# A change to a kernel

A Trainium2 kernel in raw Bass. Each change is traced through the code before it is run; then its result is given, and at the end why.

## The inputs

The reference program's inputs, by name, type and shape:

~~~text
L0_attn_x: float32 [32, 256, 128]
L0_attn_Wq: float32 [128, 128]
L0_attn_Wk: float32 [128, 128]
L0_attn_Wv: float32 [128, 128]
L0_attn_gate_w: float32 [128, 128]
L0_attn_gate_b: float32 [128]
L0_attn_p_w: float32 [128, 128]
L0_attn_p_b: float32 [128]
L0_attn_out_w: float32 [128, 128]
L0_attn_out_b: float32 [128]
L0_attn_clock_w: float32 [128, 16]
L0_attn_clock_b: float32 [16]
L0_attn_ln1_g: float32 [128]
L0_attn_ln1_b: float32 [128]
L0_attn_ln2_g: float32 [128]
L0_attn_ln2_b: float32 [128]
L0_attn_mlp_w1: float32 [128, 512]
L0_attn_mlp_b1: float32 [512]
L0_attn_mlp_w2: float32 [512, 128]
L0_attn_mlp_b2: float32 [128]
L0_ffn_centroids: float32 [8, 128]
L0_ffn_ln_g: float32 [8, 128]
L0_ffn_ln_b: float32 [8, 128]
L0_ffn_w1: float32 [8, 128, 512]
L0_ffn_b1: float32 [8, 512]
L0_ffn_w2: float32 [8, 512, 128]
L0_ffn_b2: float32 [8, 128]
L1_attn_W_in: float32 [128, 256]
L1_attn_conv_w: float32 [256, 1, 4]
L1_attn_conv_b: float32 [256]
L1_attn_W_x: float32 [256, 40]
L1_attn_W_dt: float32 [8, 256]
L1_attn_b_dt: float32 [256]
L1_attn_A_log: float32 [256, 16]
L1_attn_D: float32 [256]
L1_attn_W_out: float32 [256, 128]
L1_ffn_cn_w1: float32 [128, 128]
L1_ffn_cn_b1: float32 [128]
L1_ffn_cn_w2: float32 [128, 64]
L1_ffn_cn_b2: float32 [64]
L1_ffn_cn_w3: float32 [64, 32]
L1_ffn_cn_b3: float32 [32]
L1_ffn_cn_w4: float32 [32, 1]
L1_ffn_cn_b4: float32 [1]
L1_ffn_gc_w1: float32 [128, 64]
L1_ffn_gc_b1: float32 [64]
L1_ffn_gc_w2: float32 [64, 32]
L1_ffn_gc_b2: float32 [32]
L1_ffn_gc_w3: float32 [32, 1]
L1_ffn_gc_b3: float32 [1]
L1_ffn_adaptive_range: float32 [1]
~~~

## The kernel

This version passes the check below. Parts that the changes do not touch are left out, as marked.

~~~python
from contextlib import ExitStack, contextmanager
from itertools import count
import numpy as np
import concourse.bass as bass
from concourse import mybir
fp32 = mybir.dt.float32
bf16 = mybir.dt.bfloat16
i32 = mybir.dt.int32
ALU = mybir.AluOpType
ACT = mybir.ActivationFunctionType
AX = mybir.AxisListType
P = 128
# ... lines 13 to 15 left out
STEP = 2 * T
# ... lines 17 to 21 left out
FC = F // P
# ... lines 23 to 27 left out
DI, NS, DR, TAPS = 256, 16, 8, 4
DHV = DI // P
# ... lines 30 to 34 left out
READ = 9 + 1 + 2
# ... lines 36 to 39 left out
SCAN_SEMS = """
            made cleared_pad x_loaded0 x_loaded1 a_t a_xt a_conv a_xc a_silu a_ssm a_dtr a_dt a_pre a_abs a_relu a_exp a_u1 a_log a_back a_lost a_soft
            b_br b_cr b_b b_c b_delta b_u v_in0 v_in1
            n_u n_d n_da n_dbx n_h n_hc n_skip n_y n_yt
# ... lines 44 to 57 left out
def program(nc, dram, out):
    ctx = ExitStack()
    with ctx:
# ... lines 61 to 70 left out
        def keep(name, shape, dtype=fp32):
            return ctx.enter_context(nc.sbuf_tensor(name, shape, dtype))
# ... lines 73 to 98 left out
        c["sel"] = layer0.enter_context(nc.sbuf_tensor("sel", [P, E * FC, P], bf16))
        at = 0
# ... lines 101 to 103 left out
        at = 0
# ... lines 105 to 107 left out
        at = 0
# ... lines 109 to 113 left out
        at = 0
# ... lines 115 to 117 left out
        psum = ctx.enter_context(nc.psum_tensor("bank", [P, 8 * 512], fp32))
# ... lines 119 to 134 left out
def attention(nc, dram, d, c, psum, banks):
    with ExitStack() as ctx:
# ... lines 137 to 204 left out
        first = sb("first", [P, TS])
# ... lines 206 to 218 left out
        of, before = (log[0:1, 0, n * ETILES:(n + 1) * ETILES] for n in range(2))
        hi = sb("p_hi", [E * FC, P], bf16)
        mid = sb("p_mid", [E * FC, P], bf16)
        spare, at = g.rearrange("p c t -> p (c t)"), [0]
# ... lines 223 to 244 left out
        def since(eng, sem, count):
            if not isinstance(count, int) or count > 0:
                eng.wait_ge(sem, count)
# ... lines 248 to 278 left out
        def pe_step(pe, k, half, p, ln, front, scores, late, mid, tail):
# ... lines 280 to 320 left out
            def back(i, u):
# ... lines 322 to 325 left out
            def bias(first, last):
                for e in range(first, last):
# ... lines 328 to 363 left out
            if late:
                back(2, k - 2)
# ... lines 366 to 401 left out
            if late:
                back(3, k - 2)
# ... lines 404 to 416 left out
            if scores:
                quad(2, k - 1, q)
                back(0, k - 1)
# ... lines 420 to 465 left out
            if scores:
                weigh(3, k - 1, q)
                quad(5, k - 1, q)
                back(1, k - 1)
# ... lines 470 to 620 left out
        def dve_step(dve, k, half, p, ln, front, scores, late, mid, tail):
# ... lines 622 to 785 left out
            if tail:
# ... lines 787 to 791 left out
                dve.tensor_reduce(first[:, :], hot_f[:, :, :], AX.X, ALU.max).then_inc(s["r_dve"], 1)
                dve.wait_ge(s["r_dve"], 9 * k - 23)
                dve.tensor_tensor(hot[:, :, :], hot_f[:, :, :], first[:, :].unsqueeze(2).to_broadcast([P, TS, E]),
# ... lines 795 to 891 left out
        def steps(eng, step, first, last):
            for k in range(first, last):
# ... lines 894 to 896 left out
        def pads(eng, first, last):
            for e in range(first, last):
# ... lines 899 to 1059 left out
        def _(pool):
# ... lines 1061 to 1072 left out
            pool.tensor_copy(c["sel"][:, :, :], c["sel_cols"].unsqueeze(2).to_broadcast([P, E * FC, P])).then_inc(s["p_pool"], 1)
# ... lines 1074 to 1081 left out
def experts(nc, d, c, banks, block, s):
# ... lines 1083 to 1085 left out
    with ExitStack() as ctx:
# ... lines 1087 to 1122 left out
        def _(pe):
            def expert_of(t):
                ex = pe.value_load(c["tile_col"][0:1, 1, bass.ds(t, 1)], min_val=0, max_val=(E - 1) * FC)
                return ex * P, c["sel"][:, bass.ds(ex, FC), :].rearrange("k a p -> k (a p)"), c["sel"][:, bass.ds(ex, 1), :].rearrange("k a p -> k (a p)")
            def turned(n, j, first):
                t = n * SLOTS + j
                pe.wait_ge(s["xn"], t + 1)
                if not (first and j < 2):
                    pe.wait_ge(s["xt_sb"], t - 1)
                pe.transpose(XB[j % 2][:, 0:P], xn[j % SLOTS][:, :], c["ident"]).then_inc(s["x_t"], 1)
            def up(n, j, first, col, rows, row):
                t, bank = n * SLOTS + j, HB[j % 2]
                if not (first and j < 2):
# ... lines 1136 to 1144 left out
            def down(n, j, first, col, rows, row):
                t, bank = n * SLOTS + j, YB[j % 2]
                if not (first and j < 2):
# ... lines 1148 to 1155 left out
            def one_pass(n, behind, first, last):
                for j in range(SLOTS):
                    weights = expert_of(n * SLOTS + j)
                    if not (last and j + 2 >= SLOTS):
                        turned(n, j + 2, first)
                    up(n, j, first, *weights)
                    if behind:
                        down(behind[0], behind[1], first and behind[1] < 2, *behind[2])
# ... lines 1164 to 1173 left out
        def _(pool):
            def copy(n, j, first):
                t = n * SLOTS + j
                col = pool.value_load(c["tile_col"][0:1, 0, bass.ds(t, 1)], min_val=0, max_val=(E - 1) * F)
                if not first:
# ... lines 1179 to 1250 left out
        def _(dve):
            def features(n, j, first):
                t = n * SLOTS + j
                if not (first and j < SLOTS):
# ... lines 1255 to 1276 left out
                        result(k - 1, SLOTS - 1, a, xa).then_inc(s["o_st"], 1)
                        dve.wait_ge(s["o_st"], k)
                        dve.memset(hold[:, 0:1], 0.0)
                        for i in range(SLOTS):
                            last = dve.bn_aggr(mv[:, i, :], stats[:, i, :])
                        last.then_inc(s["mv"], 1)
                    elif j and main:
                        result(k, j - 1, r, x)
                    if j == 1 and (norm or finish):
                        dve.wait_ge(s["rs"], k)
                        dve.scalar_tensor_tensor(nm[:, :], mv[:, 0:SLOTS, 0], -1.0, rs[:, 0:SLOTS], ALU.mult, ALU.mult).then_inc(s["nm"], 1)
                    if j == 1 and finish:
                        second(0)
                        second(1)
                    if j == 2 and finish:
                        second(2)
                        second(3).then_inc(s["xno"], 1)
                    if j == 3 and again:
                        dve.wait_ge(s["y2"], k - 1)
                        if finish:
                            dve.wait_ge(s["xno"], k - 2)
                        for i in range(SLOTS):
                            last = dve.bn_stats(stats2[:, i, :], yx[b][:, i, 0:D])
                        last.then_inc(s["y2_st"], 1)
                        dve.wait_ge(s["y2_st"], k - 1)
                        dve.memset(hold[:, 1:2], 0.0)
                        for i in range(SLOTS):
                            last = dve.bn_aggr(mv[:, SLOTS + i, :], stats2[:, i, :])
                        last.then_inc(s["mv2"], 1)
            dve.memset(mv[:, :, :], 1.0)
            features(0, 0, True)
            features(0, 1, True)
            steps(dve, one_pass)
def scan_layer(nc, d, c, psum, block, s, begin):
    with ExitStack() as ctx:
        RING, EARLY = 8, 5
        sb = lambda name, shape, dtype=fp32: ctx.enter_context(nc.sbuf_tensor(name, shape, dtype))
        two = lambda name, shape, dtype=fp32: [sb(f"{name}{n}", shape, dtype) for n in range(2)]
        xn = two("g_xn", [P, TS, D])
        xpad = sb("xpad", [P, 2, T + TAPS - 1])
        xc = sb("xc", [P, STEP])
        xv = two("xv", [P, DHV, STEP])
        dtr = sb("dtr", [DR, STEP])
        pre = sb("f_pre", [P, DHV, STEP])
        mag = sb("f_mag", [P, DHV, STEP])
        one_up = sb("f_one_up", [P, DHV, STEP])
        log = sb("f_log", [P, DHV, STEP])
        delta = two("delta", [P, DHV, STEP])
        u_in = two("u_in", [P, DHV, STEP])
        row_of = sb("row_of", [P, 32])
        sel = sb("sel_rows", [P, 4, P])
        w_mean = sb("w_out_mean", [P, DHV])
        xvs = two("xvs", [P, DHV, STEP])
        b_rep = two("b_rep", [P, STEP])
        c_rep = two("c_rep", [P, STEP])
        decay = [sb(f"decay{n}", [P, 2, 2, T]) for n in range(4)]
        h = [sb(f"h{n}", [P, 2, STEP]) for n in range(RING)]
        hc = [sb(f"hc{n}", [P, 2, STEP]) for n in range(RING)]
        yt = two("yt", [P, DHV, STEP])
        u_wide = sb("u_wide", [P, 2, STEP])
        drive_0 = sb("drive_0", [P, 2, STEP])
        y2r = sb("w_y2", [P, TS, D])
        ob = sb("w_ob", [P, TS, D])
        on = sb("w_on", [P, TS, D])
        y3 = sb("w_y3", [P, TS, D])
        square = sb("w_square", [P, TS, D])
        ssq = sb("w_ssq", [P, TS])
        ln_w = sb("w_ln", [P, TS])
        rs_w = sb("w_rstd", [P, TS])
        BD = [psum[:, 2 * n * 512:(2 * n + 2) * 512] for n in range(2)]
        DL, Y, G = [psum[:, n * 512:(n + 1) * 512] for n in (4, 5)], psum[:, 6 * 512:7 * 512], psum[:, 7 * 512:8 * 512]
        x_loaded, v_in = ([s[f"{n}{i}"] for i in range(2)] for n in ("x_loaded", "v_in"))
        seq = lambda t: t.rearrange("p (b t) -> p b t", b=2)
        flat = lambda t: t.rearrange("p f t -> p (f t)")
        pair_of = lambda t: t.rearrange("p (i t) -> p i t", i=2)
        rows = lambda ap, at, lo=0: ap[bass.ds(at, STEP), lo:lo + D].rearrange("(j p) d -> p j d", p=P)
        w_x = c["w_x"].rearrange("p (f m) -> p f m", f=DHV)
        w_out = c["w_out"].rearrange("p (f m) -> p f m", f=DHV)
        def since(eng, sem, count):
            if not isinstance(count, int) or count > 0:
# ... lines 1357 to 1362 stand in the diff
                for n in range(NS):
                    yield (None if n % 2 else NS - 3 + n // 2), () if n in (1, 2) else (n,)
            elif k == 2:
                for n in range(NS - EARLY):
                    yield EARLY + n, range(n * NS // (NS - EARLY), (n + 1) * NS // (NS - EARLY))
            else:
                for n in range(NS):
                    yield n, (n,)
        def group(n):
            n %= NS
            return n // 8, (n % 8) // 2, 2 * (n % 2)
        def sp_step(sp, k, half, p, a, b, states, o, fin):
            reg = lambda v: v if isinstance(v, int) else sp.snap(v)
            q = 1 - p
            here, one_back, out_here = (reg(v) for v in (k - 1, k - 2, k * 32 - 32))
            if a and not (isinstance(k, int) and k == PAIRS - 1):
                since(sp, s["a_t"], reg(k * 1))
                sp.dma_start(xn[q][:, :, :], rows(d["yx"], reg(k * STEP + STEP), D)).then_inc(x_loaded[q], 16)
            if b:
                sp.wait_ge(s["a_silu"], reg(k * 1))
                since(sp, s["n_skip"], reg(k * 2 - 4))
                sp.dma_start(xvs[q][:, :, :], xv[q][:, :, :]).then_inc(v_in[q], 16)
            if fin:
                sp.wait_ge(s["w_y3"], reg(k - 3))
                sp.dma_start(rows(d["y3"], reg(k * STEP - 4 * STEP)), y3[:, :, :]).then_inc(s["w_stored"], 16)
            if o:
                since(sp, s["w_y3"], reg(k - 3))
                sp.dma_start(y2r[:, :, :], rows(d["yx"], reg(k * STEP - 3 * STEP))).then_inc(s["w_y2_loaded"], 16)
            if b and k >= 2:
                sp.wait_ge(s["b_u"], here)
                for i in range(2):
                    sp.dma_start(d["u_rep"][DR * i:DR * i + DR, :], u_in[q][32 * i:32 * i + DR, 0, :]).then_inc(s["d_out"], 16)
                sp.wait_ge(s["d_out"], out_here)
                since(sp, s["n_first"], one_back)
                for i in range(2):
                    sp.dma_start(u_wide[:, i, :],
                                 d["u_rep"][DR * i:DR * i + DR, :].unsqueeze(0).to_broadcast([NS, DR, STEP])).then_inc(s["d_in"], 16)
        def pe_step(pe, k, half, p, a, b, states, o, fin):
            q, u = 1 - p, k - 2
            first = u * NS
            def u_row(n):
                if n % NS == 0 and first + n or not (states if n < NS else b):
                    return
                if first + n in (0, NS // 2):
# ... lines 1407 to 1417 stand in the diff
                if not (states if n < NS else b):
                    return
                if first + n in (0, NS // 2):
                    pe.wait_ge(s["z_delta"], 1 if first + n == 0 else 2)
                elif n == NS:
                    pe.wait_ge(s["b_delta"], k - 1)
                hf, r, st = group(n)
                for i in range(2):
                    at = 32 * (st + i)
                    since(pe, s["n_da"], 2 * first + (2 * n + i - 1))
                    pe.matmul(DL[i], sel[at:at + 32, r, :], delta[p if n < NS else q][at:at + 32, hf, :],
                              start=True, stop=True, tile_position=(at, 0)).then_inc(s["n_d"], 1)
            def y_quad(i):
                if not (o if i < 0 else states):
                    return
                hf, r = (i % 8) // 4, i % 4
                if r == 0:
                    since(pe, s["n_yt"], 2 * u + hf)
                    pe.wait_ge(v_in[p], 16 * half)
                    pe.matmul(Y, c["skip_diag"][:, hf, :], xvs[p][:, hf, :], start=True, stop=False, skip_group_check=True).then_inc(s["n_skip"], 1)
                pe.wait_ge(s["n_hc"], first + 2 * i + 2)
                for st in range(4):
                    last = pe.matmul(Y[32 * st:32 * st + 32, :], c["y_sel"][:, r, :], hc[(2 * i + st // 2) % RING][:, st % 2, :],
                                     start=False, stop=r == 3, tile_position=(0, 32 * st), skip_group_check=True)
                last.then_inc(s["n_y"], 1)
            def conv(hf, taps):
                for tap in taps:
                    last = pe.matmul(seq(G), c["w_conv"][:, tap, hf * P:(hf + 1) * P], xpad[:, :, tap:tap + T],
                                     start=tap == 0, stop=tap == TAPS - 1)
                if taps[-1] == TAPS - 1:
                    last.then_inc(s["a_conv"], 1)
            def projected(which, sem):
                for hf in range(DHV):
                    last = pe.matmul(G, c["w_bc"][:, which, hf, :], xv[q][:, hf, :], start=hf == 0, stop=hf == DHV - 1)
                last.then_inc(sem, 1)
            def item(n):
                if n == 0 and a:
                    pe.wait_ge(x_loaded[p], 16 * half + 16)
                    if k == 1:
                        pe.wait_ge(s["b_c"], 1)
                    if isinstance(k, int) and k < 4:
                        since(pe, s["a_pre"], 2 * k)
                    else:
                        pe.wait_ge(s["w_ob"], k - 3)
                    for j in range(TS):
                        last = pe.transpose(G[:, j * P:(j + 1) * P], xn[p][:, j, :], c["ident"])
                    last.then_inc(s["a_t"], 1)
                elif n == 1 and b:
                    if k == 1:
                        pe.wait_ge(s["a_pre"], 2)
                    elif a:
                        pe.wait_ge(s["a_xt"], k + 1)
                    else:
                        pe.wait_ge(s["w_ob"], k - 3)
                    projected(0, s["b_br"])
                elif n == 2 and b:
                    pe.wait_ge(s["b_b"], k)
                    projected(1, s["b_cr"])
                elif n == 3 and a:
                    pe.wait_ge(s["a_xt"], k + 1)
                    if b:
                        pe.wait_ge(s["b_c"], k)
                    conv(0, (0, 1))
                elif n == 4 and a:
                    conv(0, (2, 3))
                elif n == 6 and a:
                    pe.wait_ge(s["a_xc"], k + 1)
                    conv(1, (0, 1))
                elif n == 7 and a:
                    conv(1, (2,))
                elif n == 8 and a:
                    conv(1, (3,))
                elif n == 10 and a:
                    pe.wait_ge(s["a_silu"], k + 1)
                    for hf in range(DHV):
                        last = pe.matmul(G[0:DR, :], w_x[:, hf, 2 * NS:2 * NS + DR], xv[p][:, hf, :], start=hf == 0, stop=hf == DHV - 1)
                    last.then_inc(s["a_ssm"], 1)
                elif n in (12, 13) and a:
                    hf = n - 12
                    if hf:
# ... lines 1498 to 1522 left out
        def act_step(act, k, half, p, a, b, states, o, fin):
            q, u = 1 - p, k - 2
            first = u * NS
            def decays(n):
                if not (states if n < NS else b):
                    return
                since(act, s["n_h"], first + n - 3)
                hf, r, st = group(n)
                for i in range(2):
                    g = 4 * (st + i) + r
                    act.wait_ge(s["n_d"], 2 * first + (2 * n + i + 1))
# ... lines 1534 to 1551 left out
            def item(n):
# ... lines 1553 to 1559 left out
                if n == 1 and b:
                    act.wait_ge(s["b_br"], k)
                    since(act, s["n_dbx"], driven(k - 3, NS - 1) if k >= 3 else 0)
# ... lines 1563 to 1565 left out
                    act.wait_ge(s["w_ob"], k - 3)
                    for j in range(TS):
                        last = act.activation(square[:, j, :], ob[:, j, :], ACT.Square, accum_out=ssq[:, j:j + 1])
                    last.then_inc(s["w_sq"], 1)
                if n == 2 and fin:
                    act.wait_ge(s["w_sq"], k - 3)
                    act.activation(ln_w[:, :], ssq[:, :], ACT.Ln, bias=EPS, scale=1.0 / D).then_inc(s["w_ln"], 1)
                    act.wait_ge(s["w_ln"], k - 3)
                    act.activation(rs_w[:, :], ln_w[:, :], ACT.Exp, scale=-0.5).then_inc(s["w_rs"], 1)
                if n == 4 and o:
                    states_out(1, k - 3, q)
                if n == 2 and b:
                    act.wait_ge(s["b_cr"], k)
                    since(act, s["n_hc"], NS * k - 2 * NS)
                    act.activation(c_rep[q][:, :], G, ACT.Copy).then_inc(s["b_c"], 1)
                if n == 3 and fin:
                    act.wait_ge(s["w_rs"], k - 3)
                    since(act, s["w_y3"], k - 4)
                    for j in range(TS):
                        last = act.activation(on[:, j, :], ob[:, j, :], ACT.Identity, scale=rs_w[:, j:j + 1])
                    last.then_inc(s["w_on"], 1)
                if n == 5 and a:
                    act.wait_ge(s["a_conv"], 2 * k + 1)
                    act.activation(xc[:, :], G, ACT.Copy).then_inc(s["a_xc"], 1)
                if n == 8 and a:
                    act.wait_ge(s["a_xc"], k + 1)
                    since(act, v_in[p], 16 * half)
                    if k == 2:
                        act.wait_ge(s["z_u"], 2)
                    since(act, s["b_u"], k - 2)
                    act.activation(xv[p][:, 0, :], xc[:, :], ACT.Silu, bias=c["conv_b"][:, 0:1])
                    act.wait_ge(s["a_conv"], 2 * k + 2)
                    act.activation(xv[p][:, 1, :], G, ACT.Silu, bias=c["conv_b"][:, 1:2]).then_inc(s["a_silu"], 1)
                    act.preload_act_table_set(EXP_LN)
                if n == 11 and a:
                    act.wait_ge(s["a_ssm"], k + 1)
                    act.activation(dtr[:, :], G[0:DR, :], ACT.Copy).then_inc(s["a_dtr"], 1)
                if n == 12 and states:
                    states_out(0, u, p)
                if n in (12, 13) and a:
                    hf = n - 12
                    act.wait_ge(s["a_dt"], 2 * k + (hf + 1))
                    if hf == 0:
                        if k == 1:
                            act.wait_ge(s["z_delta"], 2)
                        since(act, s["b_delta"], k - 1)
                    act.activation(pre[:, hf, :], G, ACT.Identity, bias=c["b_dt"][:, hf:hf + 1]).then_inc(s["a_pre"], 1)
                    if k == 0:
                        if hf == 0:
                            softplus(0, 0)
                        else:
                            softplus(0, 1)
                            softplus(1, 0)
                            softplus(1, 1)
                if n == 13 and a and k:
                    act.wait_ge(s["a_pre"], 2 * k + 2)
                    act.activation(mag[:, :, :], pre[:, :, :], ACT.Abs).then_inc(s["a_abs"], 1)
                if n == 15 and o:
                    act.wait_ge(s["w_proj"], k - 2)
                    since(act, s["w_on"], k - 3)
                    act.activation(ob.rearrange("p j d -> p (j d)"), G, ACT.Copy).then_inc(s["w_ob"], 1)
                if n == 14 and a and k:
                    act.wait_ge(s["a_abs"], k)
                    act.activation(mag[:, :, :], mag[:, :, :], ACT.Exp, scale=-1.0).then_inc(s["a_exp"], 1)
                    act.wait_ge(s["a_exp"], k)
                    act.activation(one_up[:, :, :], mag[:, :, :], ACT.Identity, bias=1.0).then_inc(s["a_u1"], 1)
                if n == 15 and a and k:
                    act.wait_ge(s["a_u1"], k)
                    act.activation(log[:, :, :], one_up[:, :, :], ACT.Ln).then_inc(s["a_log"], 1)
            for at, items in turns(k):
                if at is not None:
                    decays(at + 3)
                for n in items:
                    item(n)
        def dve_step(dve, k, half, p, a, b, states, o, fin):
            q, u = 1 - p, k - 2
            first = u * NS
            def drive(n):
                if n % NS == 0 and first + n or not (states if n < NS else b):
                    return
# ... lines 1646 to 1652 stand in the diff
                    return
                by_pool = n == 0 and u > 0
                dve.wait_ge(s["n_da"], 2 * first + (2 * n + 2))
                if by_pool:
                    dve.wait_ge(s["n_first"], u)
                else:
# ... lines 1659 to 1665 stand in the diff
                dve.scalar_tensor_tensor(mag[to], one_up[to], -1.0, mag[to], ALU.add, ALU.subtract).then_inc(s["z_lost"], 1)
                dve.wait_ge(s["z_lost"], hf + 1)
                dve.wait_ge(s["z_log"], hf + 1)
                dve.tensor_tensor(log[to], log[to], mag[to], ALU.subtract).then_inc(s["z_soft"], 1)
                dve.wait_ge(s["z_soft"], hf + 1)
                dve.scalar_tensor_tensor(delta[q][to], pre[to], 0.0, log[to], ALU.max, ALU.add).then_inc(s["z_delta"], 1)
                dve.wait_ge(s["z_delta"], hf + 1)
                dve.wait_ge(s["a_silu"], 1)
                dve.tensor_tensor(u_in[q][to], delta[q][to], xv[q][to], ALU.mult).then_inc(s["z_u"], 1)
            if k == 1:
                softplus(0)
                softplus(1)
            for at, _ in turns(k):
                if at is not None:
                    scan(at)
                    drive(at + 1)
        def pool_step(pool, k, half, p, a, b, states, o, fin):
            q, u = 1 - p, k - 2
            def product(n):
                if not (states if n < NS else b):
                    return
                if n % NS == 0:
                    pool.wait_ge(s["b_c"], u + 1 if n < NS else 1)
                pool.wait_ge(s["n_h"], u * NS + n + 1)
                since(pool, s["n_y"], 8 * u + ((n - RING) // 2 + 1))
                pool.tensor_tensor(hc[n % RING][:, :, :], h[n % RING][:, :, :], c_rep[p if n < NS else q][:, :].unsqueeze(1).to_broadcast([P, 2, STEP]),
                                   ALU.mult).then_inc(s["n_hc"], 1)
            def item(n):
                if n == 2 and b and k >= 2:
                    pool.wait_ge(s["a_back"], k - 1)
                    pool.tensor_tensor(mag[:, :, :], mag[:, :, :], one_up[:, :, :], ALU.subtract).then_inc(s["a_lost"], 1)
                elif n == 3 and b and k >= 2:
                    pool.wait_ge(s["a_lost"], k - 1)
                    pool.tensor_tensor(log[:, :, :], log[:, :, :], mag[:, :, :], ALU.add).then_inc(s["a_soft"], 1)
                elif n == 5 and b and k >= 2:
                    pool.wait_ge(s["a_soft"], k - 1)
                    pool.wait_ge(s["a_relu"], k - 1)
                    since(pool, s["n_d"], 2 * NS * (k - 2))
                    pool.tensor_tensor(delta[q][:, :, :], pre[:, :, :], log[:, :, :], ALU.add).then_inc(s["b_delta"], 1)
                elif n == 7 and b and k >= 2:
                    pool.wait_ge(s["b_delta"], k - 1)
                    since(pool, s["n_u"], driven(k - 3, NS - 1) if k >= 3 else 0)
                    since(pool, s["d_out"], 32 * (k - 2))
                    pool.tensor_tensor(u_in[q][:, :, :], delta[q][:, :, :], xv[q][:, :, :], ALU.mult).then_inc(s["b_u"], 1)
                elif n == 9 and fin:
                    pool.wait_ge(s["w_on"], k - 3)
                    pool.wait_ge(s["w_y2_loaded"], 16 * k - 48)
                    since(pool, s["w_stored"], 16 * k - 64)
                    pool.tensor_tensor(y3[:, :, :], on[:, :, :], y2r[:, :, :], ALU.add).then_inc(s["w_y3"], 1)
                elif n == 13 and b and k >= 2:
                    pool.wait_ge(s["d_in"], 32 * (k - 1))
                    pool.wait_ge(s["b_b"], k)
                    since(pool, s["n_h"], NS * (k - 2) + 1 if k >= 3 else 0)
                    pool.tensor_tensor(drive_0[:, :, :], u_wide[:, :, :], b_rep[q][:, :].unsqueeze(1).to_broadcast([P, 2, STEP]),
                                       ALU.mult).then_inc(s["n_first"], 1)
            for at, items in turns(k):
                if at is not None:
                    product(at)
                for n in items:
                    item(n)
        def steps(eng, step):
            def one(k, half, p):
                step(eng, k, half, p, k < PAIRS, 1 <= k <= PAIRS, 2 <= k < PAIRS + 2, 3 <= k < PAIRS + 3, 4 <= k)
            for k in range(PAIRS + 3 if step is sp_step else PAIRS + 4):
                one(k, k // 2, k % 2)
        def last_store(sp):
            k = PAIRS + 3
            sp_step(sp, k, k // 2, k % 2, False, False, False, False, True)
        @block.sync
        def _(sp):
            begin(sp)
            sp.dma_start(xn[0][:, :, :], rows(d["yx"], 0, D)).then_inc(x_loaded[0], 16)
            steps(sp, sp_step)
        @block.tensor
        def _(pe):
            begin(pe)
            pe.wait_ge(s["cleared_pad"], 1)
            pe.wait_ge(s["made"], 3)
            steps(pe, pe_step)
        @block.scalar
# ... lines 1746 to 1751 left out
        def _(dve):
# ... lines 1753 to 1760 left out
            for r in range(4):
                last = dve.tensor_copy(sel[:, r, :].rearrange("p (n e) -> p n e", e=8),
# ... lines 1763 to 1773 left out
def rotation(nc, d, c, banks, out, block, s_, scan, last_store):
# ... lines 1775 to 1778 left out
    with ExitStack() as ctx:
# ... lines 1780 to 1783 left out
        back_on, fin_on, stored = per("back"), per("fin"), per("stored")
# ... lines 1785 to 2334 left out
~~~

## The check

Each version is built for the chip and then run in the instruction-level simulator with its race detector on. The run must end, and the outputs must be finite and agree with the reference within bounds. A version can fail by a data race, a semaphore race, a deadlock, NaN or inf, wrong values, a read of memory that it has not written, or a refusal by the build. The simulator fills memory that was never written with NaN and refuses most reads of bytes that still belong to an earlier tile.

## Change 1, to the kernel above

~~~diff
--- before.py
+++ after.py
@@ -1357,6 +1357,11 @@
                 eng.wait_ge(sem, count)
         def driven(u, n):
             return (NS - 1) * u + n + 1 if n < NS else (NS - 1) * (u + 1) + n - NS + 1
+        def drive_bank(u, n):
+            return BD[(driven(u, n) - 1) % 2]
+        def before_drive(u, n):
+            pair, m = divmod(u * NS + n, NS)
+            return u * NS + n + 1 - (2 if m > 2 or pair == 0 else 3)
         def turns(k):
             if k == 1:
                 yield None, (1, 2)
@@ -1407,11 +1412,11 @@
                     pe.wait_ge(s["z_u"], 1 if first + n == 0 else 2)
                 elif n == NS + 1 and k >= 2:
                     pe.wait_ge(s["b_u"], k - 1)
-                since(pe, s["n_h"], first + n - 1)
+                since(pe, s["n_h"], before_drive(u, n))
                 hf, r, st = group(n)
                 for i in range(2):
                     at = 32 * (st + i)
-                    last = pe.matmul(BD[n % 2][:, i * STEP:(i + 1) * STEP], sel[at:at + 32, r, :], u_in[p if n < NS else q][at:at + 32, hf, :],
+                    last = pe.matmul(drive_bank(u, n)[:, i * STEP:(i + 1) * STEP], sel[at:at + 32, r, :], u_in[p if n < NS else q][at:at + 32, hf, :],
                                      start=True, stop=True, tile_position=(at, 0))
                 last.then_inc(s["n_u"], 1)
             def d_row(n):
@@ -1646,7 +1651,7 @@
                 if n == NS + (k >= 2):
                     dve.wait_ge(s["b_b"], k)
                 dve.wait_ge(s["n_u"], driven(u, n))
-                dve.tensor_tensor(pair_of(BD[n % 2]), pair_of(BD[n % 2]),
+                dve.tensor_tensor(pair_of(drive_bank(u, n)), pair_of(drive_bank(u, n)),
                                   b_rep[p if n < NS else q][:, :].unsqueeze(1).to_broadcast([P, 2, STEP]), ALU.mult).then_inc(s["n_dbx"], 1)
             def scan(n):
                 if not (states if n < NS else b):
@@ -1659,7 +1664,7 @@
                     dve.wait_ge(s["n_dbx"], driven(u, n))
                 since(dve, s["n_hc"], first + n - (RING - 1))
                 dve.tensor_tensor_scan(flat(h[n % RING]), decay[n % 4].rearrange("p i b t -> p (i b t)"),
-                                       flat(drive_0) if by_pool else BD[n % 2], 0.0, ALU.mult, ALU.add).then_inc(s["n_h"], 1)
+                                       flat(drive_0) if by_pool else drive_bank(u, n), 0.0, ALU.mult, ALU.add).then_inc(s["n_h"], 1)
             def softplus(hf):
                 to = (slice(None), hf, slice(None))
                 dve.wait_ge(s["z_u1"], hf + 1)
~~~

### Trace

1. The hunks in order.
 - Hunk 1 adds `drive_bank(u, n)`, which returns `BD[(driven(u, n) - 1) % 2]`, and `before_drive(u, n)`, a count for semaphore `n_h`.
 - Hunk 2, PE `u_row`: the `n_h` wait goes from `first + n - 1` to `before_drive(u, n)`; the matmul output goes from `BD[n % 2]` to `drive_bank(u, n)`.
 - Hunk 3, DVE `drive`: the in-place multiply moves to `drive_bank(u, n)`.
 - Hunk 4, DVE `scan`: the second scan operand moves likewise. `BD[0]` is PSUM banks 0-1 and `BD[1]` is banks 2-3.

2. Numbering of drives. `u_row` returns on `if n % NS == 0 and first + n`, so pair 0 has 16 drives and each later pair has 15, for m = 1 to 15. `driven(0, n)` gives 1 to 16, `driven(1, 1)` = 15 + 1 + 1 = 17, `driven(1, 15)` = 31 and `driven(2, 1)` = 32. For n >= NS, `driven(1, 17)` = 15*2 + 17 - 15 = 32, the same as `driven(2, 1)`. The numbering has no gap, so consecutive drives alternate between `BD[0]` and `BD[1]`.

3. Do producer and consumers name the same bank when a drive is issued in one step and scanned in the next? PE may form row m = 1 of pair 2 as (u = 1, n = 17), while DVE multiplies it as (u = 2, n = 1). Both give 32, hence `BD[31 % 2]` = `BD[1]`. At k = 1, u = -1: n = 16 gives `driven` = 1 and `BD[0]`; n = 21 gives 15*0 + 21 - 15 = 6 and `BD[1]`. At k = 2, u = 0, n = 5 also gives 6. The names agree because `driven` agrees.

4. Pair 0 against the passing code. The bank is `(n + 1 - 1) % 2` = n % 2 and the count is x + 1 - 2 = x - 1 with x = `u*NS + n`, exactly the old `first + n - 1`. With u = -1, n = 16: x = 0, count -1, and `since` skips it. Nothing changes until pair 1.

5. Is the new wait strong enough? Drive D must not overwrite its bank before the scan of drive D - 2 is done. The scan of state x raises `n_h` to x + 1, the pool-fed scans included, since every `scan` ends in `.then_inc(s["n_h"], 1)`.
 - Pair 1, m = 1: x = 17, D = 17, D - 2 = 15 is pair 0, m = 14, state 14; required `n_h` is 15. `before_drive` gives 18 - 3 = 15.
 - Pair 1, m = 2: x = 18, D = 18, D - 2 = 16 is state 15; required 16. It gives 19 - 3 = 16.
 - Pair 1, m = 3: x = 19, D - 2 = 17 is state 17; required 18. It gives 20 - 2 = 18.
 - Pair 1, m = 15: x = 31, D - 2 is state 29; required 30. It gives 30.
 - Pair 2, m = 1: x = 33, D = 32, D - 2 = 30 is pair 1, m = 14, state 30; required 31. It gives 34 - 3 = 31.
 - Pair 2, m = 2: x = 34, D - 2 = 31 is state 31; required 32, given 32.
 The last pair repeats this with an offset of 16 per pair. The special case m = 0 in a later pair never reaches the wait, because of the early return.

6. Bank conflict. PE may now write m = 1 of pair 1 (D = 17, `BD[0]`) while DVE scans state 15 (D = 16, `BD[1]`). Those are banks 0-1 against 2-3. PE writes m = 2 (D = 18, `BD[1]`) only after state 15 is scanned; DVE is then in scan 0, which reads `flat(drive_0)` from SBUF, or in the multiply or the scan of m = 1 on `BD[0]`. For m = 3 on `BD[0]`, `n_h` 18 means that the scan of m = 1 is done. The Trainium skill's page on PSUM asks for separation by bank and quadrant, and this gives separate banks.

7. Does DVE touch a bank before PE fills it? `dve.wait_ge(s["n_u"], driven(u, n))` precedes the multiply, and `last.then_inc(s["n_u"], 1)` rides on the second matmul. The skill says matmuls complete in program order, so the first matmul is also done. The scan waits for `n_dbx` at `driven(u, n)`, so the same-engine read after write has its semaphore. The accumulation flags do not depend on the parity: both matmuls have `start=True, stop=True`, each filling its own 512-column half, a whole bank. With i = 0 and i = 1 on different row tiles, their banks still differ.

8. Consecutive drives can come from different row tiles. m = 15 of one pair and m = 1 of the next, which formerly shared `BD[1]`, now lie in different pairs of banks. Drives D and D + 2 are separated by the `n_h` wait, so no two row tiles meet in one bank.

9. Did the removed strength of the `n_h` wait protect something else? For m = 1 the old count was 16 in pair 1 and the new one is 15; for m = 2 it goes from 17 to 16.
 - The m = 1 row's `u_in` needs `b_u`. The old count 16 covered only scans through state 15, which never implied it; `pe.wait_ge(s["b_u"], k - 1)` at `n == NS + 1` is the direct wait. Rewriting `u_in` is held by `since(pool, s["n_u"], driven(k - 3, NS - 1) ...)`, still the last read of that pair.
 - `delta` and `DL` are guarded by `n_d` and `n_da`, `hc` by `n_y` and `n_hc`, and `xvs` by `v_in` and `n_skip`. None uses PE's view of `n_h`.

10. `b_rep` in the DVE multiply of m = 1: `drive(at + 1)` reaches only n = 16 at k >= 2, so the `b_b` wait at `NS + 1` is not met there. Is the read then unordered? At the next step `scan(0)` first waits for `n_first`, and Pool's product waited for `b_b` at k before giving it. `scan(0)` precedes `drive(1)` on DVE, so the read is ordered. Overwriting `b_rep` waits for `n_dbx` at `driven(k - 3, NS - 1)`, unchanged in meaning.

11. Deadlock. No wait is raised and no increment or issue is moved. From pair 1 on, the counts for m = 1, 2 drop by one, and all others match the old values. PE can only proceed earlier. Each semaphore of the scan layer keeps its one incrementing engine, and the new thresholds are reached by DVE's ordered scans.

12. Names and operands. Both helpers stand in `scan_layer` beside `driven`, before the step functions, and `BD` and `NS` are defined. The operand is the same kind of 1024-column PSUM slice. `k` comes from a Python `range`, so `divmod` works on plain integers.

13. The end of the layer. The last drive may now end in another half of the four banks. `y_quad` waits for `n_hc`, which Pool gives only after `n_h`, so PE has every scan behind it once the last quad has run. The calls of `y_quad` and `u_row` lie in lines 1498 to 1522, left out, as is most of the layer that follows; nothing printed depends on the old parity.

14. Weighing. No fault was found. The riskiest new access is PE's write of row m = 1 in a later pair while DVE still scans the previous state 15; it is closed by `(driven(u, n) - 1) % 2`, which puts them in different banks, together with the count x - 2, which is the exact release of D - 2. The remaining doubt is some unprinted user of `BD`. The forecast is a pass.

Verdict before the run: it passes the check (chance of passing: 94 in 100).

### Result

The version passed the check. It also gave the right result on a Trainium2 chip.

## Why change 1 passed

A near version failed with a data race:

~~~text
PsumBankConflict: PSUM bank conflict (core 0): PE WRITE(bank) and the earlier DVE READ(bank) both use PSUM bank 0, partitions 0-31, and nothing orders them: the earlier instruction is DVE instruction #2513 and engine PE is only synchronized with DVE instructions through #2507.
[cut]
~~~

From that version to this one:

~~~diff
--- before.py
+++ after.py
@@ -1361,6 +1361,6 @@
             return BD[(driven(u, n) - 1) % 2]
         def before_drive(u, n):
-            back = 2 if n > 2 or not u else 3
-            return NS * u + n + 1 - back if n < NS else NS * u + n + 1 - (2 if n > NS + 2 else 3)
+            pair, m = divmod(u * NS + n, NS)
+            return u * NS + n + 1 - (2 if m > 2 or pair == 0 else 3)
         def turns(k):
             if k == 1:
~~~

The version holds because `before_drive` waits for the scan that frees the bank two drives back. From pair 1 on, state m = 0 has no PE drive, so m = 1 and m = 2 use x - 2 and every other row uses x - 1, with x = `u * NS + n`. For x = 17 the count is 15, for x = 18 it is 16 and for x = 19 it is 18, each the scan of drive D - 2.

The easiest place to break is pair 0 issued ahead at k = 1, where u = -1 and n >= NS. Row n = 18 is x = 2, drive 3, on `BD[0]`; it must wait for the scan of state 0, `n_h` at 1. The near version treated all n >= NS up to NS + 2 as a later pair: -16 + 18 + 1 - 3 = 0, which `since` skips. PE could then write bank 0 while DVE still used drive 1 there. The message's PE WRITE after a DVE READ on bank 0 fits this; the message does not name the lines, so the pair is likely the i = 0 matmul of that row and the scan or multiply of drive 1.

`pair, m = divmod(u * NS + n, NS)` with `pair == 0` gives 3 - 2 = 1. For all other rows issued, the two formulas agree or both give no wait. The rule of one bank and quadrant at a time stands in the Trainium skill's PSUM page and in the message.

The trace in hindsight. The forecast was right. Steps 4 and 5 decided it. Step 4 put every pair 0 row at x - 1, which covers x = 2, though it tried only x = 0 by number; the near version broke at x = 2. Step 5's counts of 15, 16, 18, 30, 31 and 32 recount correctly. Step 14 ranked row m = 1 of a later pair as riskiest, while the near failure lay at k = 1. The result settles the doubt about an unprinted user of `BD` for the tested run, and the chip result was also right. Step 13 named the left-out lines 1498 to 1522, where `u_row` is called.

To carry over. When bank parity follows a running count that skips an item in all pairs but the first, recompute the release count from the absolute index for each pair boundary, including first-pair rows issued ahead under a negative u.
